# A change to a kernel

A Trainium2 kernel in raw Bass. Each change is traced through the code before it is run; then its result is given, and at the end why.

## The inputs

The reference program's inputs, by name, type and shape:

~~~text
x: float32 [4, 128, 128]
ctx_1024: float32 [4, 2048, 128]
mask_BxS2_bk0: bool [4, 2048]
L0_xattn_g1: float32 [128]
L0_xattn_b1: float32 [128]
L0_xattn_g2: float32 [128]
L0_xattn_b2: float32 [128]
L0_xattn_Wq: float32 [128, 1024]
L0_xattn_Wkv: float32 [128, 2048]
L0_xattn_Wout: float32 [1024, 128]
L0_attn_w_qkv: float32 [384, 128]
L0_attn_w_proj: float32 [128, 128]
L0_attn_b_proj: float32 [128]
L0_ffn_router_w: float32 [128, 8]
L0_ffn_expert_bias: float32 [8]
L0_ffn_w1: float32 [8, 128, 128]
L0_ffn_w2: float32 [8, 128, 128]
L0_ffn_w3: float32 [8, 128, 128]
L0_ffn_sw1: float32 [128, 128]
L0_ffn_sw2: float32 [128, 128]
L0_ffn_sw3: float32 [128, 128]
L1_attn_Wq: float32 [128, 128]
L1_attn_bq: float32 [128]
L1_attn_Wk: float32 [128, 128]
L1_attn_bk: float32 [128]
L1_attn_Wv: float32 [128, 128]
L1_attn_bv: float32 [128]
L1_attn_Wo: float32 [128, 128]
L1_attn_bo: float32 [128]
L1_attn_rel_bias: float32 [32, 16]
L1_attn_W1: float32 [128, 128]
L1_attn_b1: float32 [128]
L1_attn_W2: float32 [128, 128]
L1_attn_b2: float32 [128]
L1_ffn_shared_w1: float32 [256, 128]
L1_ffn_shared_w2: float32 [128, 256]
L1_ffn_expert_w1: float32 [8, 256, 128]
L1_ffn_expert_w2: float32 [8, 128, 256]
L1_ffn_router_w: float32 [8, 128]
L1_ffn_ln_gamma: float32 [128]
L1_ffn_ln_beta: float32 [128]
~~~

## The kernel

This version passes the check below. Parts that the changes do not touch are left out, as marked.

~~~python
from contextlib import ExitStack
import numpy as np
import concourse.bass as bass
from concourse import mybir
F32 = mybir.dt.float32
F32R = mybir.dt.float32r
BF16 = mybir.dt.bfloat16
U8 = mybir.dt.uint8
U32 = mybir.dt.uint32
ALU = mybir.AluOpType
ACT = mybir.ActivationFunctionType
AX = mybir.AxisListType
P = 128
B = 4
CTX = 2048
CT = CTX // P
KT = CT + 1
H, DH = 16, 64
NQ = 4
QH = H // NQ
QC = QH * P
PASSES = B * NQ
TILES = PASSES * KT
E = 8
FE = 2 * (E + 1)
HA = 16
NEG = 1.0e30
EPS = 1e-5
MAGIC = 1.5 * 2.0 ** 23
SETUP_SLOTS = ([[("wv", 0), ("wv", 1)], [("wv", 2), ("wv", 3)]]
               + [[("wvo", i), ("wvo", i + 1)] for i in range(0, 8, 2)]
               + [[("wT", 0), ("wT", 1)], [("wT", 2)]] + [[("bias", i)] for i in range(4)]
               + [[], [], [], [("scale", 0)], [("scale", 1)]] + [[("tern", i)] for i in range(27)]
               + [[("w1T", i), ("w2T", i)] for i in range(5)] + [[("store", 0)]])
TAIL_SLOTS = [
    [("ln", 0)], [("a_norm", 0)], [("a_hT", 0)], [("a_qkv", 0)], [("a_mask", 0)], [],
    [("a_s", 0), ("a_s", 1)], [("a_s", 2), ("a_s", 3), ("a_ln", 0)], [("a_ln", 1), ("a_soft", 0)],
    [("a_ln", 2), ("a_soft", 1)], [("a_ln", 3), ("a_soft", 2)], [("a_soft", 3)], [],
    [("a_pv", 0)], [("a_oT", 0)], [("a_proj", 0), ("ln", 1)],
    [("f_norm", 0)], [("f_hT", 0)], [("f_log", 0), ("f_h", 0)], [("f_h", 1), ("f_h", 2)], [("f_h", 3), ("f_h", 4)],
    [("f_silu", 0)], [("f_pick", 0)], [("f_gate", 0)], [("f_y", 0), ("f_y", 1)], [("f_y", 2), ("ln", 2)],
    [("x_norm", 0), ("x_c", 0), ("x_c", 1)], [("x_c", 2), ("x_c", 3)], [("x_hT", 0)],
    [("x_s", 0), ("x_s", 1)], [("x_s", 2), ("x_s", 3)], [("x_exp", 0)], [("x_exp", 1), ("x_p", 0)],
    [("x_p", 1), ("x_p", 2)], [("x_p", 3)], [("x_o", 0), ("ln", 3)],
    [("e_norm", 0)], [("e_hT", 0)], [("e_qkv", 0)], [("e_turn", 0)], [("e_keys", 0)], [("e_v", 0)],
    [("e_s", 0), ("e_s", 1)], [("e_s", 2), ("e_s", 3), ("e_att", 0)], [("e_att", 1), ("e_p", 0)],
    [("e_att", 2), ("e_p", 1)], [("e_att", 3), ("e_p", 2)], [("e_p", 3)], [("e_o", 0)], [("e_back", 0)], [("e_oT", 0)],
    [("e_wo", 0), ("ln", 4)], [("e_norm", 1)], [("e_zT", 0)], [("e_f1", 0)], [("e_ff", 0), ("ln", 5)],
    [("e_norm", 2), ("ln", 6)], [("g_norm", 0)], [("g_hT", 0)], [("g_log", 0), ("g_h", 0)],
    [("g_h", 1), ("g_h", 2)], [("g_h", 3), ("g_h", 4)], [("g_silu", 0), ("g_pick", 0)],
    [("g_y", 0), ("g_y", 1)], [("g_y", 2), ("g_out", 0)]]
SETUP_STEPS = sum(SETUP_SLOTS, [])
TAIL_STEPS = sum(TAIL_SLOTS, [])
QUIET = {"scale", "tern", "store", "ln", "a_norm", "a_mask", "a_ln", "a_soft", "f_norm", "f_silu", "f_pick", "f_gate",
         "x_norm", "x_exp", "e_norm", "e_turn", "e_keys", "e_att", "e_back", "g_norm", "g_silu", "g_pick", "g_out"}
EARLY_FILLS = [("wk", i) for i in range(4)] + [("wq", i) for i in range(2)]
SETUP_FILLS = EARLY_FILLS + [s for s in SETUP_STEPS if s[0] not in QUIET]
TAIL_FILLS = [s for s in TAIL_STEPS if s[0] not in QUIET]
def setup_fill(name, i):
    return SETUP_FILLS.index((name, i)) + 1
def tail_fill(b, name, i=0):
    return len(SETUP_FILLS) + b * len(TAIL_FILLS) + TAIL_FILLS.index((name, i)) + 1
def key_steps(b):
    return [("key", b, i) for i in range(5)] + [("mask", b, i) for i in range(4)] + [("q", b, i) for i in range(2)]
def pass_steps(k):
    return ([("Q", k, i) for i in range(2)] + [("max", k, i) for i in range(4 * QH)] + [("lat", k, 0), ("mT", k, 0)])
def mx_slots(k):
    slots = [[] for _ in range(KT)]
    last = 11
    if k:
        slots[1], slots[2] = [("y", k - 1, 0)], [("y", k - 1, 1)]
    if k + 1 < PASSES:
        todo = pass_steps(k + 1)
        if (k + 1) % NQ == 0:
            todo = key_steps((k + 1) // NQ) + todo
        for j, step in enumerate(todo[:-1]):
            slots[j * last // len(todo[:-1])].append(step)
        slots[last].append(todo[-1])
    return slots
MX_ORDER = key_steps(0) + pass_steps(0)
for _k in range(PASSES):
    for _slot in mx_slots(_k):
        MX_ORDER += _slot
MX_ORDER += [("y", PASSES - 1, 0), ("y", PASSES - 1, 1)]
MX_NUMBER = {step: n for n, step in enumerate(MX_ORDER)}
FIRST_TAIL_SLOT = 3
def beside(slots, slot):
    first = FIRST_TAIL_SLOT if slots is TAIL_SLOTS else 0
    at = slot - first
    return slots[at] if 0 <= at < len(slots) else []
assert FIRST_TAIL_SLOT + len(TAIL_SLOTS) <= NQ * KT and len(SETUP_SLOTS) <= NQ * KT
LN_A, LN_F, LN_C, LN_E, LN_Z, LN_Z2, LN_G = range(7)
LNS = 7
def build(nc, A, out):
    with ExitStack() as ctx:
        def sb(name, shape, dt=F32):
            return ctx.enter_context(nc.sbuf_tensor(name, shape, dt))
        def psum(name, cols=512):
            return ctx.enter_context(nc.psum_tensor(name, [P, cols], F32))
        def sem(name):
            return ctx.enter_context(nc.semaphore(name))
        ps_s = [psum(f"ps_s{i}") for i in range(2)]
        ps_o = [psum(f"ps_o{i}") for i in range(2)]
        mxb = [psum(f"mx{i}") for i in range(2)]
        tlb = [psum(f"tl{i}") for i in range(2)]
        con = sb("con", [P, 2 * P + HA + 4 + E])
        ident = con[:, 0:P]
        causal = con[:, P:2 * P]
        hmask = con[:, 2 * P:2 * P + HA]
        gmask = con[:, 2 * P + HA:2 * P + HA + 4]
        iota = con[:, 2 * P + HA + 4:]
        identb = sb("identb", [P, P], BF16)
        onehot = sb("onehot", [32, 2 * P])
        relb = sb("relb", [32, HA])
        ones = sb("ones", [1, P])
        half = sb("half", [P, KT])
        wkT = sb("wkT", [P, 8, 2, P])
        wq2 = sb("wq2", [P, H * DH])
        wvo = sb("wvo", [P, H, 2, P + 1])
        wT = sb("wT", [P, 11, P])
        relB = sb("relB", [P, HA, P])
        rw0 = sb("rw0", [P, E])
        ebias = sb("ebias", [P, E])
# ... lines 124 to 129 left out
        tern_dram = nc.dram_tensor("ternary_weights", (2, P, FE * P), F32, kind="Internal").ap()
# ... lines 131 to 156 left out
        prob = sb("prob", [P, 3, QC])
        probh = sb("probh", [P, 3, QC], F32R)
        probl = sb("probl", [P, 3, QC], F32R)
# ... lines 160 to 171 left out
        qk, vk = small(6, 2), sb("vk", [P, 4, P])
        v9 = sb("v9", [P, HA, 9])
        s16 = sb("s16", [P, 2, HA])
        sc8 = sb("sc8", [P, 6, E])
        idx = sb("idx", [P, E], U32)
        idf = sb("idf", [P, E])
        st = sb("st", [P, 12])
        outT = ar[0][:, 0:512]
        outX = ar[0][:, 512:1024].rearrange("p (c t) -> p c t", c=HA)
        lst = sb("lst", [P, 6])
        lmv = sb("lmv", [P, 2])
        lve = sb("lve", [P, 1])
        lrs = sb("lrs", [P, 1])
        rc = sb("rc", [P, HA])
        tern = [sb("tern1", [P, 3, FE]), sb("tern2", [P, 3, E + 1])]
        fwa = ar[2].rearrange("p (w e n) -> p w e n", w=2, e=E + 1)
        fwb = ar[1][:, (E + 1) * P:].rearrange("p (e n) -> p e n", e=E + 1)
        w1T, w2T = (a.rearrange("p (t n) -> p t n", n=P) for a in (ar[1], ar[2]))
        d_con = sem("constants_loaded")
        d_w0 = sem("attention_weights_loaded")
        d_cols = sem("columns_loaded")
        d_wn = sem("square_weights_loaded")
        d_l1 = sem("ternary_sources_loaded")
        d_brd = sem("broadcast_biases_loaded")
        d_x = sem("latents_loaded")
        d_ctx = sem("context_loaded")
        d_fwa, d_fwb = sem("swiglu_in_loaded"), sem("swiglu_out_loaded")
        d_raw = sem("raw_context_loaded")
        d_tern = sem("ternary_stored")
        d_w1, d_w2 = sem("ternary_w1_loaded"), sem("ternary_w2_loaded")
        d_crow = sem("query_rows_fetched")
# ... lines 203 to 216 left out
        k_split = sem("keys_split")
        k_h = sem("high_part_done")
        k_mask = sem("mask_bias_ready")
        ln_var, ln_rstd = sem("variance_ready"), sem("rstd_ready")
        m_nm = sem("negmax_ready")
        m_rows = sem("lowered_rows_split")
        s_full = sem("scores_full")
        s_exp = sem("exp_done")
        s_ph = sem("prob_high_done")
        s_pl = sem("prob_low_done")
        s_pv = sem("pv_done")
        s_oc = sem("sums_evacuated")
        v_chain, a_chain, g_chain = sem("vector_chain"), sem("scalar_chain"), sem("pool_chain")
        t_ln = sem("tail_log_done")
        t_soft = sem("tail_softplus_done")
        t_mask = sem("tail_expanded")
        t_smx = sem("context_negmax_ready")
        t_sexp = sem("tail_exp_done")
        t_silu = sem("tail_silu_done")
# ... lines 236 to 243 left out
        def tile(k, i):
            return KT * k + i + 1
        def place(n):
            return (n - 1) // KT, (n - 1) % KT
        def mx_of(step):
            return mxb[MX_NUMBER[step] % 2]
        def mx_read(eng, step):
            eng.wait_ge(mx_full, MX_NUMBER[step] + 1)
        def mx_done(ins, step):
            return ins.then_inc(mx_free[MX_NUMBER[step] % 2], 1)
        def mx_wait_done(eng, step):
            n = MX_NUMBER[step]
            eng.wait_ge(mx_free[n % 2], n // 2 + 1)
        def tl_done(ins, fill):
            return ins.then_inc(tl_free[fill % 2], 1)
        def tl_wait_done(eng, fill):
            eng.wait_ge(tl_free[fill % 2], (fill + 1) // 2)
        def tail_read(eng, b, name, i=0):
            tl_wait_done(eng, tail_fill(b, name, i))
        def high_count(step):
            return 1 + [s for s in MX_ORDER if s[0] in ("key", "Q")].index(step)
        block = ctx.enter_context(nc.Block())
        def load_batch(sp, b):
            if b:
                sp.wait_ge(k_split, 5 * b)
                mx_wait_done(sp, ("key", b - 1, 4))
                sp.wait_ge(k_mask, 2 * b)
            sp.dma_start(xf[:, 0:CT, :], A["ctx_1024"][b].rearrange("(p t) d -> p t d", t=CT)).then_inc(d_ctx, 16)
            sp.dma_start(masku[:, :], A["mask_BxS2_bk0"][b].rearrange("(p t) -> p t", t=CT)).then_inc(d_ctx, 16)
            if b >= 3:
                sp.wait_ge(d_out, 16 * (b - 2))
            sp.dma_start(xs[:, b % 3, :], A["x"][b]).then_inc(d_x, 16)
        @block.sync
        def _(sp):
            for n, i in (("L0_xattn_g1", 0), ("L0_xattn_g2", 1), ("L0_xattn_b1", 2), ("L0_xattn_b2", 3)):
                sp.dma_start(cols[:, i:i + 1], A[n].rearrange("(p o) -> p o", o=1)).then_inc(d_cols, 16)
            sp.dma_start(con[:, :], A["con"]).then_inc(d_con, 16)
            load_batch(sp, 0)
            for n, i in (("L1_ffn_ln_gamma", 4), ("L1_ffn_ln_beta", 5), ("L1_attn_b1", 6)):
                sp.dma_start(cols[:, i:i + 1], A[n].rearrange("(p o) -> p o", o=1)).then_inc(d_brd, 16)
            sp.dma_start(onehot[:, :], A["onehot"]).then_inc(d_wn, 16)
            sp.dma_start(relb[:, :], A["L1_attn_rel_bias"]).then_inc(d_wn, 16)
            sp.dma_start(wn[:, 0:3, :], A["L0_attn_w_qkv"].rearrange("(s p) c -> p s c", p=P)).then_inc(d_wn, 16)
            for i, n in enumerate(("L0_attn_w_proj", "L1_attn_Wq", "L1_attn_Wk", "L1_attn_Wv", "L1_attn_Wo",
                                   "L1_attn_W1", "L1_attn_W2")):
                sp.dma_start(wn[:, 3 + i, :], A[n]).then_inc(d_wn, 16)
            sp.dma_start(wn[0:E, 10, :], A["L1_ffn_router_w"]).then_inc(d_wn, 16)
            sp.dma_start(rw0[:, :], A["L0_ffn_router_w"]).then_inc(d_brd, 16)
            for dst, n in ((ebias[:, :], "L0_ffn_expert_bias"), (bproj[:, :], "L0_attn_b_proj"), (bqkv[:, 0, :], "L1_attn_bq"),
                           (bqkv[:, 1, :], "L1_attn_bk"), (bqkv[:, 2, :], "L1_attn_bv"), (b_o[:, :], "L1_attn_bo"),
                           (b_2[:, :], "L1_attn_b2")):
                sp.dma_start(dst, A[n].partition_broadcast(P)).then_inc(d_brd, 16)
            def mx_step(step):
                name, k, i = step
                q = [a[0:1, k % 2, :, :, :].rearrange("o h v q -> o h (v q)").bitcast(F32) for a in (Qh, Ql)]
                if name == "max" and i == 2:
                    mx_wait_done(sp, ("Q", k, 0))
                    mx_wait_done(sp, ("Q", k, 1))
                    if k:
                        sp.wait_ge(m_rows, k)
                    for part in range(2):
                        sp.dma_start(crow[:, part, :, :].rearrange("h v q -> h (v q)"), q[part]).then_inc(d_crow, 16)
                elif name == "mT":
                    sp.wait_ge(m_rows, k + 1)
                    for part in range(2):
                        sp.dma_start(q[part], lrow[:, part, :, :].rearrange("h v q -> h (v q)").bitcast(F32)).then_inc(d_row, 16)
            def setup(name, i):
                if name == "wT" and i == 0:
                    tl_wait_done(sp, setup_fill("wvo", 7))
                    w1v = w1q.rearrange("p (t d) -> p t d", d=P)
                    sp.dma_start(w1v[:, 0:2 * E, :],
                                 A["L1_ffn_expert_w1"].rearrange("e (c p) d -> p (e c) d", p=P)).then_inc(d_l1, 16)
                    sp.dma_start(w1v[:, 2 * E:FE, :], A["L1_ffn_shared_w1"].rearrange("(c p) d -> p c d", p=P)).then_inc(d_l1, 16)
                    sp.dma_start(w2q[:, 0:2 * E * P].rearrange("p (e f) -> p e f", e=E),
                                 A["L1_ffn_expert_w2"].rearrange("e d f -> d e f")).then_inc(d_l1, 16)
                    sp.dma_start(w2q[:, 2 * E * P:], A["L1_ffn_shared_w2"]).then_inc(d_l1, 16)
                elif name == "store":
                    for j, (w, src) in enumerate((("w1T", w1q), ("w2T", w2q))):
                        tl_wait_done(sp, setup_fill(w, 4))
                        sp.dma_start(tern_dram[j], src).then_inc(d_tern, 16)
# ... lines 324 to 348 left out
            for n in range(1, TILES + 1):
# ... lines 350 to 355 left out
                for step in beside(SETUP_SLOTS if b == 0 else TAIL_SLOTS, KT * q + i):
                    setup(*step) if b == 0 else tail(b - 1, *step)
            for step in TAIL_STEPS:
                tail(B - 1, *step)
            sp.wait_ge(d_out, 16 * B)
        @block.tensor
        def _(pe):
            def tl_start(n):
                if n > 2:
                    tl_wait_done(pe, n - 2)
                return tlb[n % 2]
            def mm(o, l, r, start=True, stop=True):
                return pe.matmul(o, l, r, start=start, stop=stop)
            def setup(name, i):
                if name in QUIET:
                    return
                tl = tl_start(setup_fill(name, i))
                if name in ("wk", "wv"):
                    for j in range(2):
                        c = 2 * i + j + (8 if name == "wv" else 0)
                        last = mm(tl[:, 256 * j:256 * j + 256], wkv_sb[:, P * c:P * c + P],
                                  tt[:, :, :].rearrange("p v d -> p (v d)"))
                elif name == "wq":
                    last = mm(tl[:, :], tt[:, 1, :], wq_sb[:, 512 * i:512 * i + 512])
                elif name == "wvo":
                    if i == 0:
                        tl_wait_done(pe, setup_fill("wv", 3))
                    v, par, g = i // 4, i // 2 % 2, i % 2
                    for j in range(4):
                        c, r = 4 * g + j, 64 * par
                        last = mm(tl[:, P * j:P * j + P], wvT[r:r + 64, c, v, :], wout_sb[r:r + 64, c, :])
                elif name == "wT":
                    if i == 0:
                        pe.wait_ge(d_wn, 16 * 11)
                    for j in range(4 * i, min(4 * i + 4, 11)):
                        o = P * (j - 4 * i)
                        if j < 10:
                            last = pe.transpose(tl[:, o:o + P], wn[:, j, :], ident)
                        else:
                            last = pe.transpose(tl[:, o:o + E], wn[0:E, j, :], ident[0:E, 0:E])
                elif name == "bias":
                    for j in range(32):
                        k = 32 * i + j
                        last = mm(tl[:, HA * j:HA * j + HA], onehot[:, P - 1 - k:2 * P - 1 - k], relb[:, :])
                else:
                    pe.wait_ge(c_tern, 1)
                    w = w1q if name == "w1T" else w2q
                    for j in range(4 * i, min(4 * i + 4, FE)):
                        last = pe.transpose(tl[:, P * (j - 4 * i):P * (j - 4 * i) + P], w[:, P * j:P * j + P], ident)
                last.then_inc(tl_full, 1)
            def mx_step(step):
                name, k, i = step
                n = MX_NUMBER[step]
                mx = mx_of(step)
                if name == "key" and i == 0:
                    pe.wait_ge(k_one, k + 1)
                if name == "mask" and i == 0:
                    pe.wait_ge(k_mask, 2 * k + 2)
                    pe.wait_ge(c_id, 1)
                if name == "y" and i == 0:
                    pe.wait_ge(s_oc, 2 * k + 2)
                if name == "mT":
                    pe.wait_ge(m_nm, k + 1)
                if n > 1:
                    pe.wait_ge(mx_free[n % 2], n // 2)
                if name == "key":
                    for t in range(4 * i, min(4 * i + 4, KT)):
                        last = pe.transpose(mx[:, P * (t - 4 * i):P * (t - 4 * i) + P], xf[:, t, :], ident)
                elif name == "mask":
                    for j in range(4):
                        t = 4 * i + j
                        last = mm(mx[:, P * j:P * j + P], maskbb[:, t:t + 1].to_broadcast([P, P]), identb[:, :])
                elif name == "q":
                    for j in range(4):
                        c = 4 * i + j
                        last = mm(mx[:, P * j:P * j + P], wq2[:, P * c:P * c + P], latT[:, :])
                elif name == "Q":
                    for v in range(2):
                        for j in range(2):
                            c, r = 2 * (k % NQ) + j, 64 * i
                            o = 256 * v + P * j
                            last = mm(mx[:, o:o + P], wkT[r:r + 64, c, v, :], qT[r:r + 64, c, :])
                elif name == "max":
                    hh, c = divmod(i, 4)
                    last = mm(mx[:, :], Qh[:, k % 2, hh, 0, :], xTh[:, k // NQ % 2, 512 * c:512 * c + 512])
                elif name == "lat":
                    for hh in range(QH):
                        last = mm(mx[:, P * hh:P * hh + P], Qh[:, k % 2, hh, 1, :], xTh[:, k // NQ % 2, CTX:])
                elif name == "mT":
                    last = pe.transpose(mx[0:QH, 0:P], nm[:, :], ident)
                else:
                    for j in range(2):
                        hh = 2 * i + j
                        o = mx[:, (P + 1) * j:(P + 1) * (j + 1)]
                        mm(o, oc[:, P * hh:P * hh + P], wvo[:, QH * (k % NQ) + hh, 0, :], True, False)
                        last = mm(o, ol[:, P * hh:P * hh + P], wvo[:, QH * (k % NQ) + hh, 1, :], False, True)
                last.then_inc(mx_full, 1)
            def scores(n):
# ... lines 454 to 456 left out
                if i == 0:
                    pe.wait_ge(d_row, 32 * (k + 1))
                v = 0 if i < CT else 1
                qh, ql = (q[:, k % 2, :, v, :] for q in (Qh, Ql))
                kh, kl = (x[:, k // NQ % 2, P * i:P * i + P] for x in (xTh, xTl))
                o = ps_s[n % 2][:, :]
                mm(o, kh, ql, True, False)
                mm(o, kl, qh, False, False)
                mm(o, kh, qh, False, True).then_inc(s_full, 1)
            def values(n):
                k, i = place(n)
                pe.wait_ge(s_pl, n)
                if k % NQ == 0 and i % 4 == 0:
                    pe.wait_ge(k_split, 5 * (k // NQ) + i // 4 + 1)
                if i in (0, CT) and k:
                    pe.wait_ge(s_oc, 2 * k - 1 + (i == CT))
                first, stop = i in (0, CT), i in (CT - 1, CT)
                o = ps_o[i == CT][:, :]
                ph, pl = probh[:, n % 3, :], probl[:, n % 3, :]
                mm(o, xh[:, i, :], pl, first, False)
                mm(o, xl[:, i, :], ph, False, False)
                mm(o, xh[:, i, :], ph, False, stop).then_inc(s_pv, 1)
            def tail(b, name, i):
                if name in QUIET:
                    return
                tl = tl_start(tail_fill(b, name, i))
                if name == "a_hT":
                    pe.wait_ge(h_ready, 6 * b + 1)
                    last = pe.transpose(tl[:, 0:P], h, ident)
                elif name == "a_qkv":
                    tail_read(pe, b, "a_hT")
                    mm(tl[:, 0:P], wT[:, 0, :], hT)
                    mm(tl[:, P:2 * P], wT[:, 1, :], hT)
                    last = mm(tl[:, 2 * P:3 * P], hT, wT[:, 2, :])
                elif name == "a_s":
                    pe.wait_ge(t_mask, 8 * b + i + 1)
                    last = mm(tl[:, :], qk[:, P:2 * P], ar[2][:, 512 * i:512 * i + 512])
                elif name == "a_pv":
                    pe.wait_ge(t_mask, 8 * b + 8)
                    for n in range(HA):
                        last = mm(tl[:, 9 * n:9 * n + 9], ar[1][:, P * n:P * n + P], v9[:, n, :])
                elif name == "a_oT":
# ... lines 499 to 622 left out
        def _(act):
            chain = [0]
            def link(ins):
                chain[0] += 1
                ins.then_inc(a_chain, 1)
                act.wait_ge(a_chain, chain[0])
            def setup(name, i):
                if name in QUIET:
                    return
                act.wait_ge(tl_full, setup_fill(name, i))
                tl = tlb[setup_fill(name, i) % 2]
                if name in ("wk", "wv"):
                    dst = wkT if name == "wk" else wvT
                    ins = act.copy(dst[:, 2 * i:2 * i + 2, :, :].rearrange("p c v d -> p (c v d)"), tl[:, :])
                elif name == "wq":
                    ins = act.mul(wq2[:, 512 * i:512 * i + 512], tl[:, :], 1.0 / DH ** 0.5)
                elif name == "wvo":
                    v, par, g = i // 4, i // 2 % 2, i % 2
                    h0 = 8 * g + par
                    ins = act.copy(wvo[:, h0:h0 + 7:2, v, 0:P], tl[:, :].rearrange("p (j d) -> p j d", j=4))
                elif name == "wT":
                    if i < 2:
                        ins = act.copy(wT[:, 4 * i:4 * i + 4, :].rearrange("p s c -> p (s c)"), tl[:, :])
                    else:
                        act.copy(wT[:, 8:10, :].rearrange("p s c -> p (s c)"), tl[:, 0:256])
                        ins = act.copy(wT[:, 10, 0:E], tl[:, 256:256 + E])
                elif name == "bias":
                    ins = act.copy(relB[:, :, 32 * i:32 * i + 32], tl[:, :].rearrange("p (k h) -> p h k", h=HA))
                else:
                    m = P * min(4, FE - 4 * i)
                    ins = act.copy((w1q if name == "w1T" else w2q)[:, 512 * i:512 * i + m], tl[:, 0:m])
                tl_done(ins, setup_fill(name, i))
            def mx_step(step):
                name, k, i = step
                mx = mx_of(step)
                if name == "key":
                    c = slice(512 * i, 512 * i + P * min(4, KT - 4 * i))
                    mx_read(act, step)
                    act.copy(xTh[:, k % 2, c], mx[:, 0:c.stop - c.start]).then_inc(k_h, 1)
                elif name == "mask":
                    mx_read(act, step)
                    mx_done(act.copy(maskrow[:, 512 * i:512 * i + 512], mx[:, :]), step)
                elif name == "q":
                    mx_read(act, step)
                    mx_done(act.copy(qT[:, 4 * i:4 * i + 4, :].rearrange("p c q -> p (c q)"), mx[:, :]), step)
                elif name == "Q":
                    mx_read(act, step)
                    act.copy(Qh[:, k % 2, i:i + 3:2, :, :].rearrange("p j v q -> p v j q"), mx[:, :].rearrange("p (v j q) -> p v j q", v=2, j=2)).then_inc(k_h, 1)
            def expo(n):
                k, i = place(n)
                act.wait_ge(s_full, n)
                if n > 3:
                    act.wait_ge(s_pl, n - 3)
                act.activation(prob[:, n % 3, :], ps_s[n % 2][:, :], ACT.Exp,
                               bias=maskb[:, k // NQ % 2, i:i + 1]).then_inc(s_exp, 1)
            def high(n):
                act.wait_ge(s_exp, n)
                if n > 3:
                    act.wait_ge(s_pv, n - 3)
                act.copy(probh[:, n % 3, :], prob[:, n % 3, :]).then_inc(s_ph, 1)
            def sums(k, which):
                act.wait_ge(s_pv, tile(k, CT - 1 + which))
                if k:
                    mx_read(act, ("y", k - 1, 1))
                act.copy((oc, ol)[which][:, :], ps_o[which][:, :]).then_inc(s_oc, 1)
            def exp_set():
                act.preload_act_table_set("natural_log_exp_and_others")
            def tail(b, name, i):
                if name == "a_ln":
                    tail_read(act, b, "a_s", i)
                    s, t = (a[:, 512 * i:512 * i + 512] for a in (ar[0], ar[1]))
                    link(act.activation(t, s, ACT.Abs))
                    link(act.activation(t, t, ACT.Exp, scale=-1.0))
                    act.activation(t, t, ACT.Ln, bias=1.0).then_inc(t_ln, 1)
                elif name in ("f_log", "g_log"):
                    tail_read(act, b, name)
                    act.activation(sc8[:, 1, :], sc8[:, 0, :], ACT.Exp, bias=st[:, 0:1], accum_out=st[:, 1:2]).then_inc(t_sexp, 1)
                elif name == "f_silu":
                    tail_read(act, b, "f_h", 4)
                    act.activation(ar[1][:, 0:(E + 1) * P], ar[0][:, 0:(E + 1) * P], ACT.Silu).then_inc(t_silu, 1)
                    exp_set()
                elif name == "x_exp":
                    act.wait_ge(t_smx, b + 1)
                    for c in (2 * i, 2 * i + 1):
                        a = ar[0][:, 512 * c:512 * c + 512]
                        act.activation(a, a, ACT.Exp, bias=st[:, 0:1], accum_out=st[:, 8 + c:9 + c]).then_inc(t_sexp, 1)
                elif name == "e_s":
                    tl = tlb[tail_fill(b, name, i) % 2]
# ... lines 711 to 752 left out
        def _(dve):
            chain = [0]
            def link(ins):
                chain[0] += 1
                ins.then_inc(v_chain, 1)
                dve.wait_ge(v_chain, chain[0])
            def affine_matrices():
                dve.wait_ge(d_con, 16)
                dve.wait_ge(d_cols, 16 * 4)
                dve.wait_ge(c_pool, 1)
                for v in range(2):
                    link(dve.tensor_scalar(tt[:, v, :], ident, cols[:, v:v + 1], None, ALU.mult))
                    link(dve.tensor_copy(tt[:, v, 0:1], cols[:, 2 + v:3 + v]))
                    ins = dve.tensor_scalar(tt[0:1, v, 1:P], ones[0:1, 1:P], cols[0:1, v:v + 1], -1.0, ALU.mult, ALU.mult)
                    if v == 0:
                        link(ins)
                ins.then_inc(c_tt, 1)
            def setup(name, i):
                if name != "scale":
                    return
                dve.wait_ge(d_l1, 64)
                s3, w, width = ((tern[0], w1q, P), (tern[1], w2q, 2 * P))[i]
                link(dve.tensor_reduce(s3[:, 0, :], w.rearrange("p (t d) -> p t d", d=width), AX.X, ALU.add,
                                       apply_absolute_value=True))
                link(dve.tensor_scalar(s3[:, 0, :], s3[:, 0, :], 1.0 / width, 1e-5, ALU.mult, ALU.max))
                link(dve.reciprocal(s3[:, 1, :], s3[:, 0, :]))
                dve.tensor_scalar(s3[:, 2, :], s3[:, 0, :], -1.0, None, ALU.mult).then_inc(c_scale, 1)
            def key_stats(b, t):
                if t == 0:
                    dve.wait_ge(d_ctx, 32 * (b + 1))
                ins = dve.bn_stats(stats[:, t, :], xf[:, t, :])
                if t == CT - 1:
                    link(ins)
            def key_variance(b):
                for t in range(CT):
                    ins = dve.bn_aggr(mv[:, t, :], stats[:, t, :])
                link(ins)
                dve.tensor_scalar(veps[:, 0:CT], mv[:, 0:CT, 1], EPS, None, ALU.add).then_inc(k_var, 1)
            def key_normalise(b, t):
                if t == 0:
                    dve.wait_ge(k_rstd, 3 * b + 1)
                return dve.tensor_scalar(xf[:, t, :], xf[:, t, :], mv[:, t, 0:1], rstd[:, t:t + 1], ALU.subtract, ALU.mult)
# ... lines 795 to 807 left out
            def key_split(b, j):
                ts = slice(4 * j, min(4 * j + 4, KT))
                dve.wait_ge(k_one, b + 1)
                if b:
                    dve.wait_ge(s_pv, tile(NQ * b - 1, ts.stop - 1))
                link(dve.tensor_copy(xh[:, ts, :], xf[:, ts, :]))
                dve.tensor_tensor(xl[:, ts, :], xf[:, ts, :], xh[:, ts, :].bitcast(F32), ALU.subtract).then_inc(k_split, 1)
            def mx_step(step):
                name, k, i = step
                mx = mx_of(step)
                if name == "key":
                    dve.wait_ge(k_h, high_count(step))
                    c = slice(512 * i, 512 * i + P * min(4, KT - 4 * i))
                    if i == 4:
                        dve.tensor_copy(latT[:, :], mx[:, 0:P])
                    mx_done(dve.tensor_tensor(xTl[:, k % 2, c], mx[:, 0:c.stop - c.start], xTh[:, k % 2, c].bitcast(F32),
                                              ALU.subtract), step)
                elif name == "Q":
                    dve.wait_ge(k_h, high_count(step))
                    mx_done(dve.tensor_tensor(Ql[:, k % 2, i:i + 3:2, :, :].rearrange("p j v q -> p v j q"), mx[:, :].rearrange("p (v j q) -> p v j q", v=2, j=2),
                                              Qh[:, k % 2, i:i + 3:2, :, :].rearrange("p j v q -> p v j q").bitcast(F32), ALU.subtract), step)
                elif name == "max":
                    hh, c = divmod(i, 4)
                    mx_read(dve, step)
                    mx_done(dve.tensor_tensor_reduce(junk[:, MX_NUMBER[step] % 2, :], mx[:, :], maskrow[:, 512 * c:512 * c + 512], 1.0, -3.0e38,
                                                     ALU.add, ALU.max, mxs[:, hh, c:c + 1]), step)
                elif name == "lat":
                    mx_read(dve, step)
                    mx_done(dve.tensor_reduce(mxs[:, :, 4], mx[:, :].rearrange("p (h k) -> p h k", h=QH), AX.X, ALU.max), step)
                    mx_wait_done(dve, step)
                    mx_wait_done(dve, ("max", k, 4 * QH - 1))
                    dve.tensor_reduce(nm[:, :], mxs[:, :, :], AX.X, ALU.max, negate=True).then_inc(m_nm, 1)
                elif name == "mT":
                    mx_read(dve, step)
                    dve.wait_ge(d_crow, 32 * (k + 1))
                    link(dve.tensor_tensor(low_sum[:, :, :], crow[:, 0, :, :], crow[:, 1, :, :], ALU.add))
                    mx_done(dve.tensor_tensor(low_sum[:, :, :], low_sum[:, :, :],
                                              mx[0:QH, 0:P].unsqueeze(1).to_broadcast([QH, 2, P]), ALU.add), step)
                    mx_wait_done(dve, step)
                    if k:
                        dve.wait_ge(d_row, 32 * k)
                    link(dve.tensor_copy(lrow[:, 0, :, :], low_sum[:, :, :]))
                    dve.tensor_tensor(lrow[:, 1, :, :], low_sum[:, :, :], lrow[:, 0, :, :].bitcast(F32),
                                      ALU.subtract).then_inc(m_rows, 1)
                elif name == "y":
                    x = xs[:, k // NQ % 3, :]
                    y = mx[:, 0:2 * (P + 1)].rearrange("p (j c) -> p j c", j=2)
                    mx_read(dve, step)
                    link(dve.reciprocal(rl[:, :], y[:, :, P]))
                    link(dve.scalar_tensor_tensor(x, y[:, 0, 0:P], rl[:, 0:1], x, ALU.mult, ALU.add))
                    mx_done(dve.scalar_tensor_tensor(x, y[:, 1, 0:P], rl[:, 1:2], x, ALU.mult, ALU.add), step)
                    mx_wait_done(dve, step)
            def low(n):
                dve.wait_ge(s_ph, n)
                if n > 3:
                    dve.wait_ge(s_pv, n - 3)
                dve.tensor_tensor(probl[:, n % 3, :], prob[:, n % 3, :], probh[:, n % 3, :].bitcast(F32), ALU.subtract).then_inc(s_pl, 1)
            def stats_of(b, which, src, eps=EPS):
                link(dve.bn_stats(lst[:, :], src))
                link(dve.bn_aggr(lmv[:, :], lst[:, :]))
                dve.tensor_scalar(lve[:, :], lmv[:, 1:2], eps, None, ALU.add).then_inc(ln_var, 1)
            def norm(b, which, src, dst):
                dve.wait_ge(ln_rstd, LNS * b + which + 1)
                return dve.tensor_scalar(dst, src, lmv[:, 0:1], lrs[:, 0:1], ALU.subtract, ALU.mult)
            def tail(b, name, i):
                x = xs[:, b % 3, :]
                fill = None if name in QUIET else tail_fill(b, name, i)
                tl = fill and tlb[fill % 2]
                if fill and name != "e_s":
                    dve.wait_ge(tl_full, fill)
                def done(ins):
                    tl_done(ins, fill)
                    tl_wait_done(dve, fill)
                if name == "ln":
                    encoder = i in (LN_Z, LN_Z2)
                    stats_of(b, i, zt if encoder else x, 0.0 if encoder else EPS)
                elif name == "a_norm":
                    norm(b, LN_A, x, h).then_inc(h_ready, 1)
                elif name in ("a_hT", "f_hT", "x_hT", "e_hT", "e_zT"):
# ... lines 887 to 890 left out
                elif name == "a_s":
                    if b == 0 and i == 0:
                        dve.wait_ge(d_tern, 32)
                    done(dve.tensor_copy(ar[0][:, 512 * i:512 * i + 512], tl[:, :]))
                elif name == "a_soft":
                    dve.wait_ge(t_ln, 4 * b + i + 1)
                    s, t = (a[:, 512 * i:512 * i + 512] for a in (ar[0], ar[1]))
# ... lines 898 to 1025 left out
                key_normalise(0, t)
            key_latents(0, 0)
            key_latents(0, 1)
            for step in key_steps(0):
                mx_step(step)
            for step in pass_steps(0):
                mx_step(step)
            for j in range(5):
                key_split(0, j)
            low(1)
            for n in range(1, TILES + 1):
                k, i = place(n)
                if n + 1 <= TILES:
                    low(n + 1)
                for step in mx_slots(k)[i]:
                    mx_step(step)
                b, q = divmod(k, NQ)
                if b + 1 < B:
                    if q == 1 and i < CT:
                        key_stats(b + 1, i)
                    if q == 1 and i == CT:
                        key_variance(b + 1)
                    if q == 2 and i < CT:
                        key_normalise(b + 1, i)
                    if q == 2 and i == CT:
                        key_latents(b + 1, 0)
                        key_latents(b + 1, 1)
                    if q == 3 and i in (5, 9, 13):
                        key_split(b + 1, (i - 5) // 4)
                if b and q == 0 and i in (0, 1):
                    key_split(b, 3 + i)
                slot = KT * q + i
                for step in beside(SETUP_SLOTS if b == 0 else TAIL_SLOTS, slot):
                    setup(*step) if b == 0 else tail(b - 1, *step)
            for i in range(2):
                mx_step(("y", PASSES - 1, i))
# ... lines 1062 to 1064 left out
        def _(pool):
            chain = [0]
            def link(ins):
                chain[0] += 1
                ins.then_inc(g_chain, 1)
                pool.wait_ge(g_chain, chain[0])
            def mask(b):
                pool.wait_ge(d_ctx, 32 * (b + 1))
                if b > 1:
                    pool.wait_ge(s_exp, tile(NQ * (b - 1), -1))
                pool.tensor_scalar(maskb[:, b % 2, 0:CT], masku[:, :], -1.0, NEG, ALU.add, ALU.mult).then_inc(k_mask, 1)
                pool.tensor_scalar(maskbb[:, :], masku[:, :], -1.0, NEG, ALU.add, ALU.mult).then_inc(k_mask, 1)
            def key_power(b, which):
                pool.wait_ge(k_var, 3 * b + which + 1)
                c = slice(0, CT) if which == 0 else slice(CT, KT)
                pool.tensor_tensor(rstd[:, c], veps[:, c], half[:, c], ALU.pow).then_inc(k_rstd, 1)
            def key_ones(b):
                pool.wait_ge(k_xf, b + 1)
                pool.memset(xf[:, :, 0:1], 1.0).then_inc(k_one, 1)
            def setup(name, t):
                if name != "tern":
                    return
                pool.wait_ge(c_scale, 2)
                s3, w, width, j = (tern[0], w1q, P, t) if t < FE else (tern[1], w2q, 2 * P, t - FE)
                a = w[:, width * j:width * j + width]
                s, inv, neg = (s3[:, c, j:j + 1] for c in range(3))
                link(pool.tensor_scalar(a, a, inv, MAGIC, ALU.mult, ALU.add))
                link(pool.tensor_scalar(a, a, -MAGIC, s, ALU.add, ALU.mult))
                ins = pool.tensor_scalar(a, a, s, neg, ALU.min, ALU.max)
                link(ins) if t < 26 else ins.then_inc(c_tern, 1)
            def power(b, which):
                pool.wait_ge(ln_var, LNS * b + which + 1)
                pool.tensor_tensor(lrs[:, :], lve[:, :], half[:, 0:1], ALU.pow).then_inc(ln_rstd, 1)
            def tail(b, name, i):
                if name == "ln":
                    power(b, i)
                elif name == "a_mask":
                    tail_read(pool, b, "a_qkv")
                    if b == 0:
                        pool.wait_ge(d_tern, 32)
                    for c in range(0, HA, 4):
                        pool.tensor_tensor(ar[2][:, P * c:P * c + 512].rearrange("p (h q) -> p h q", h=4),
                                           qk[:, 0:P].unsqueeze(1).to_broadcast([P, 4, P]),
                                           hmask[:, c:c + 4].unsqueeze(2).to_broadcast([P, 4, P]), ALU.mult).then_inc(t_mask, 1)
                elif name == "a_soft":
                    sp, pm = (a[:, 512 * i:512 * i + 512].rearrange("p (h q) -> p h q", h=4) for a in (ar[0], ar[1]))
                    pool.wait_ge(t_soft, 4 * b + i + 1)
                    link(pool.tensor_tensor(pm, sp, causal.unsqueeze(1).to_broadcast([P, 4, P]), ALU.mult))
                    pool.tensor_tensor(pm, pm, sp, ALU.mult).then_inc(t_mask, 1)
                elif name == "e_keys":
                    pool.wait_ge(e_kt, b + 1)
                    for n4 in range(4):
                        c = 512 + P * n4
                        pool.tensor_tensor(ar[2][:, 512 * n4:512 * n4 + 512].rearrange("p (g k) -> p g k", g=4),
                                           ar[1][:, c:c + P].unsqueeze(1).to_broadcast([P, 4, P]),
                                           gmask.unsqueeze(2).to_broadcast([P, 4, P]), ALU.mult).then_inc(e_kx, 1)
            pool.memset(ones[:, :], 1.0).then_inc(c_pool, 1)
            pool.memset(half[:, :], -0.5)
            for j in range(2):
                pool.memset(maskb[:, j, CT:KT], 0.0)
            pool.memset(v9[:, :, 8:9], 1.0)
            link(pool.memset(wvo[:, :, :, P:P + 1], 0.0))
            link(pool.memset(wvo[0:1, :, :, P:P + 1], 1.0))
            mask(0)
            for which in range(3):
                key_power(0, which)
            key_ones(0)
            for n in range(1, TILES + 1):
                k, i = place(n)
                b, q = divmod(k, NQ)
                if b + 1 < B:
                    if q == 1 and i == CT:
                        mask(b + 1)
                        key_power(b + 1, 0)
                    if q == 2 and i == CT:
                        key_power(b + 1, 1)
                        key_power(b + 1, 2)
                        key_ones(b + 1)
                slot = KT * q + i
                for step in beside(SETUP_SLOTS if b == 0 else TAIL_SLOTS, slot):
                    setup(*step) if b == 0 else tail(b - 1, *step)
            for step in TAIL_STEPS:
                tail(B - 1, *step)
_INS = ['x', 'ctx_1024', 'mask_BxS2_bk0', 'L0_xattn_g1', 'L0_xattn_b1', 'L0_xattn_g2', 'L0_xattn_b2', 'L0_xattn_Wq',
        'L0_xattn_Wkv', 'L0_xattn_Wout', 'L0_attn_w_qkv', 'L0_attn_w_proj', 'L0_attn_b_proj', 'L0_ffn_router_w',
        'L0_ffn_expert_bias', 'L0_ffn_w1', 'L0_ffn_w2', 'L0_ffn_w3', 'L0_ffn_sw1', 'L0_ffn_sw2', 'L0_ffn_sw3',
        'L1_attn_Wq', 'L1_attn_bq', 'L1_attn_Wk', 'L1_attn_bk', 'L1_attn_Wv', 'L1_attn_bv', 'L1_attn_Wo', 'L1_attn_bo',
        'L1_attn_rel_bias', 'L1_attn_W1', 'L1_attn_b1', 'L1_attn_W2', 'L1_attn_b2', 'L1_ffn_shared_w1',
        'L1_ffn_shared_w2', 'L1_ffn_expert_w1', 'L1_ffn_expert_w2', 'L1_ffn_router_w', 'L1_ffn_ln_gamma',
        'L1_ffn_ln_beta']
def constants():
    con = np.zeros((P, 2 * P + HA + 4 + E), np.float32)
    con[:, 0:P] = np.eye(P)
    con[:, P:2 * P] = np.triu(np.ones((P, P)))
    p = np.arange(P)
    con[p, 2 * P + p // 8] = np.float32(8 ** -0.5)
    con[p, 2 * P + HA + p // 32] = 1.0
    con[:, 2 * P + HA + 4:] = np.arange(E)
    n = -(np.arange(2 * P) - (P - 1))
    far = np.maximum(np.abs(n), 1).astype(np.float32) / np.float32(8)
    large = 8 + (np.log(far) / np.float32(np.log(16.0)) * np.float32(8)).astype(np.int32)
    bucket = (n < 0) * 16 + np.where(np.abs(n) < 8, np.abs(n), np.minimum(large, 15))
    onehot = np.zeros((32, 2 * P), np.float32)
    onehot[bucket, np.arange(2 * P)] = 1.0
    return con, onehot
def kernel(**inputs):
# ... lines 1171 to 1174 left out
    con, onehot = constants()
    given = {name: np.ascontiguousarray(inputs[name]) for name in _INS}
    given.update(con=con, onehot=onehot)
    arrays, aps = {}, {}
    for name, a in given.items():
        arrays[f"in_{name}"] = a
        aps[name] = nc.dram_tensor(f"in_{name}", a.shape, _mybir.dt.from_np(a.dtype), kind="ExternalInput").ap()
    out = nc.dram_tensor("out_x", (B, P, P), F32, kind="ExternalOutput").ap()
# ... lines 1183 to 1186 left out
~~~

## The check

Each version is built for the chip and then run in the instruction-level simulator with its race detector on. The run must end, and the outputs must be finite and agree with the reference within bounds. A version can fail by a data race, a semaphore race, a deadlock, NaN or inf, wrong values, a read of memory that it has not written, or a refusal by the build. The simulator fills memory that was never written with NaN and refuses most reads of bytes that still belong to an earlier tile.

## Change 1, to the kernel above

~~~diff
--- before.py
+++ after.py
@@ -29,7 +29,7 @@
 MAGIC = 1.5 * 2.0 ** 23
 SETUP_SLOTS = ([[("wv", 0), ("wv", 1)], [("wv", 2), ("wv", 3)]]
                + [[("wvo", i), ("wvo", i + 1)] for i in range(0, 8, 2)]
-               + [[("wT", 0), ("wT", 1)], [("wT", 2)]] + [[("bias", i)] for i in range(4)]
+               + [[("wT", 0), ("wT", 1)], [("rel", 0), ("wT", 2)], []] + [[("bias", i)] for i in range(4)]
                + [[], [], [], [("scale", 0)], [("scale", 1)]] + [[("tern", i)] for i in range(27)]
                + [[("w1T", i), ("w2T", i)] for i in range(5)] + [[("store", 0)]])
 TAIL_SLOTS = [
@@ -51,7 +51,7 @@
     [("g_y", 0), ("g_y", 1)], [("g_y", 2), ("g_out", 0)]]
 SETUP_STEPS = sum(SETUP_SLOTS, [])
 TAIL_STEPS = sum(TAIL_SLOTS, [])
-QUIET = {"scale", "tern", "store", "ln", "a_norm", "a_mask", "a_ln", "a_soft", "f_norm", "f_silu", "f_pick", "f_gate",
+QUIET = {"rel", "scale", "tern", "store", "ln", "a_norm", "a_mask", "a_ln", "a_soft", "f_norm", "f_silu", "f_pick", "f_gate",
          "x_norm", "x_exp", "e_norm", "e_turn", "e_keys", "e_att", "e_back", "g_norm", "g_silu", "g_pick", "g_out"}
 EARLY_FILLS = [("wk", i) for i in range(4)] + [("wq", i) for i in range(2)]
 SETUP_FILLS = EARLY_FILLS + [s for s in SETUP_STEPS if s[0] not in QUIET]
@@ -83,6 +83,8 @@
         MX_ORDER += _slot
 MX_ORDER += [("y", PASSES - 1, 0), ("y", PASSES - 1, 1)]
 MX_NUMBER = {step: n for n, step in enumerate(MX_ORDER)}
+def on_pool(n):
+    return n % 2 == 1
 FIRST_TAIL_SLOT = 3
 def beside(slots, slot):
     first = FIRST_TAIL_SLOT if slots is TAIL_SLOTS else 0
@@ -110,8 +112,11 @@
         gmask = con[:, 2 * P + HA:2 * P + HA + 4]
         iota = con[:, 2 * P + HA + 4:]
         identb = sb("identb", [P, P], BF16)
-        onehot = sb("onehot", [32, 2 * P])
-        relb = sb("relb", [32, HA])
+        onehot = sb("onehot", [96, 2 * P])
+        onehotb = sb("onehotb", [96, 2 * P], BF16)
+        relb = sb("relb", [96, 2, HA])
+        relparts = sb("relparts", [96, 2, HA], BF16)
+        relb3 = sb("relb3", [96, HA], BF16)
         ones = sb("ones", [1, P])
         half = sb("half", [P, KT])
         wkT = sb("wkT", [P, 8, 2, P])
@@ -190,6 +195,8 @@
         d_con = sem("constants_loaded")
         d_w0 = sem("attention_weights_loaded")
         d_cols = sem("columns_loaded")
+        d_rel = sem("position_bias_loaded")
+        c_rel = sem("position_bias_split")
         d_wn = sem("square_weights_loaded")
         d_l1 = sem("ternary_sources_loaded")
         d_brd = sem("broadcast_biases_loaded")
@@ -223,7 +230,7 @@
         s_full = sem("scores_full")
         s_exp = sem("exp_done")
         s_ph = sem("prob_high_done")
-        s_pl = sem("prob_low_done")
+        s_pl = [sem("prob_low_done_even"), sem("prob_low_done_odd")]
         s_pv = sem("pv_done")
         s_oc = sem("sums_evacuated")
         v_chain, a_chain, g_chain = sem("vector_chain"), sem("scalar_chain"), sem("pool_chain")
@@ -260,6 +267,14 @@
             eng.wait_ge(tl_free[fill % 2], (fill + 1) // 2)
         def tail_read(eng, b, name, i=0):
             tl_wait_done(eng, tail_fill(b, name, i))
+        def low(eng, n):
+            eng.wait_ge(s_ph, n)
+            if n > 3:
+                eng.wait_ge(s_pv, n - 3)
+            eng.tensor_tensor(probl[:, n % 3, :], prob[:, n % 3, :], probh[:, n % 3, :].bitcast(F32),
+                              ALU.subtract).then_inc(s_pl[n % 2], 1)
+        def low_wait_done(eng, n):
+            eng.wait_ge(s_pl[n % 2], (n + 1) // 2)
         def high_count(step):
             return 1 + [s for s in MX_ORDER if s[0] in ("key", "Q")].index(step)
         block = ctx.enter_context(nc.Block())
@@ -281,13 +296,14 @@
             load_batch(sp, 0)
             for n, i in (("L1_ffn_ln_gamma", 4), ("L1_ffn_ln_beta", 5), ("L1_attn_b1", 6)):
                 sp.dma_start(cols[:, i:i + 1], A[n].rearrange("(p o) -> p o", o=1)).then_inc(d_brd, 16)
-            sp.dma_start(onehot[:, :], A["onehot"]).then_inc(d_wn, 16)
-            sp.dma_start(relb[:, :], A["L1_attn_rel_bias"]).then_inc(d_wn, 16)
             sp.dma_start(wn[:, 0:3, :], A["L0_attn_w_qkv"].rearrange("(s p) c -> p s c", p=P)).then_inc(d_wn, 16)
             for i, n in enumerate(("L0_attn_w_proj", "L1_attn_Wq", "L1_attn_Wk", "L1_attn_Wv", "L1_attn_Wo",
                                    "L1_attn_W1", "L1_attn_W2")):
                 sp.dma_start(wn[:, 3 + i, :], A[n]).then_inc(d_wn, 16)
             sp.dma_start(wn[0:E, 10, :], A["L1_ffn_router_w"]).then_inc(d_wn, 16)
+            for j in range(3):
+                sp.dma_start(onehot[32 * j:32 * j + 32, :], A["onehot"]).then_inc(d_rel, 16)
+                sp.dma_start(relb[32 * j:32 * j + 32, 0, :], A["L1_attn_rel_bias"]).then_inc(d_rel, 16)
             sp.dma_start(rw0[:, :], A["L0_ffn_router_w"]).then_inc(d_brd, 16)
             for dst, n in ((ebias[:, :], "L0_ffn_expert_bias"), (bproj[:, :], "L0_attn_b_proj"), (bqkv[:, 0, :], "L1_attn_bq"),
                            (bqkv[:, 1, :], "L1_attn_bk"), (bqkv[:, 2, :], "L1_attn_bv"), (b_o[:, :], "L1_attn_bo"),
@@ -386,7 +402,7 @@
                         last = mm(tl[:, P * j:P * j + P], wvT[r:r + 64, c, v, :], wout_sb[r:r + 64, c, :])
                 elif name == "wT":
                     if i == 0:
-                        pe.wait_ge(d_wn, 16 * 11)
+                        pe.wait_ge(d_wn, 16 * 9)
                     for j in range(4 * i, min(4 * i + 4, 11)):
                         o = P * (j - 4 * i)
                         if j < 10:
@@ -394,9 +410,11 @@
                         else:
                             last = pe.transpose(tl[:, o:o + E], wn[0:E, j, :], ident[0:E, 0:E])
                 elif name == "bias":
+                    if i == 0:
+                        pe.wait_ge(c_rel, 1)
                     for j in range(32):
                         k = 32 * i + j
-                        last = mm(tl[:, HA * j:HA * j + HA], onehot[:, P - 1 - k:2 * P - 1 - k], relb[:, :])
+                        last = mm(tl[:, HA * j:HA * j + HA], onehotb[:, P - 1 - k:2 * P - 1 - k], relb3[:, :])
                 else:
                     pe.wait_ge(c_tern, 1)
                     w = w1q if name == "w1T" else w2q
@@ -465,7 +483,7 @@
                 mm(o, kh, qh, False, True).then_inc(s_full, 1)
             def values(n):
                 k, i = place(n)
-                pe.wait_ge(s_pl, n)
+                low_wait_done(pe, n)
                 if k % NQ == 0 and i % 4 == 0:
                     pe.wait_ge(k_split, 5 * (k // NQ) + i // 4 + 1)
                 if i in (0, CT) and k:
@@ -672,7 +690,7 @@
                 k, i = place(n)
                 act.wait_ge(s_full, n)
                 if n > 3:
-                    act.wait_ge(s_pl, n - 3)
+                    low_wait_done(act, n - 3)
                 act.activation(prob[:, n % 3, :], ps_s[n % 2][:, :], ACT.Exp,
                                bias=maskb[:, k // NQ % 2, i:i + 1]).then_inc(s_exp, 1)
             def high(n):
@@ -857,11 +875,6 @@
                     link(dve.scalar_tensor_tensor(x, y[:, 0, 0:P], rl[:, 0:1], x, ALU.mult, ALU.add))
                     mx_done(dve.scalar_tensor_tensor(x, y[:, 1, 0:P], rl[:, 1:2], x, ALU.mult, ALU.add), step)
                     mx_wait_done(dve, step)
-            def low(n):
-                dve.wait_ge(s_ph, n)
-                if n > 3:
-                    dve.wait_ge(s_pv, n - 3)
-                dve.tensor_tensor(probl[:, n % 3, :], prob[:, n % 3, :], probh[:, n % 3, :].bitcast(F32), ALU.subtract).then_inc(s_pl, 1)
             def stats_of(b, which, src, eps=EPS):
                 link(dve.bn_stats(lst[:, :], src))
                 link(dve.bn_aggr(lmv[:, :], lst[:, :]))
@@ -1032,11 +1045,10 @@
                 mx_step(step)
             for j in range(5):
                 key_split(0, j)
-            low(1)
             for n in range(1, TILES + 1):
                 k, i = place(n)
-                if n + 1 <= TILES:
-                    low(n + 1)
+                if n + 1 <= TILES and not on_pool(n + 1):
+                    low(dve, n + 1)
                 for step in mx_slots(k)[i]:
                     mx_step(step)
                 b, q = divmod(k, NQ)
@@ -1082,6 +1094,17 @@
                 pool.wait_ge(k_xf, b + 1)
                 pool.memset(xf[:, :, 0:1], 1.0).then_inc(k_one, 1)
             def setup(name, t):
+                if name == "rel":
+                    pool.wait_ge(d_rel, 96)
+                    left = relb[:, 1, :]
+                    link(pool.tensor_copy(relparts[:, 0, :], relb[:, 0, :]))
+                    link(pool.tensor_tensor(left, relb[:, 0, :], relparts[:, 0, :], ALU.subtract))
+                    link(pool.tensor_copy(relparts[:, 1, :], left))
+                    link(pool.tensor_tensor(left, left, relparts[:, 1, :], ALU.subtract))
+                    for j in range(3):
+                        rows = slice(32 * j, 32 * j + 32)
+                        pool.tensor_copy(relb3[rows, :], relparts[rows, j, :] if j < 2 else left[rows, :])
+                    pool.tensor_copy(onehotb[:, :], onehot[:, :]).then_inc(c_rel, 1)
                 if name != "tern":
                     return
                 pool.wait_ge(c_scale, 2)
@@ -1129,8 +1152,11 @@
             for which in range(3):
                 key_power(0, which)
             key_ones(0)
+            low(pool, 1)
             for n in range(1, TILES + 1):
                 k, i = place(n)
+                if n + 1 <= TILES and on_pool(n + 1):
+                    low(pool, n + 1)
                 b, q = divmod(k, NQ)
                 if b + 1 < B:
                     if q == 1 and i == CT:
~~~

### Trace

1. The hunks in order.
- `SETUP_SLOTS`: `("rel", 0)` precedes `("wT", 2)`; an empty slot follows.
- `QUIET` gains `"rel"`.
- `on_pool(n)` is true for odd n.
- `onehot` becomes [96, 256], `relb` [96, 2, 16]; new bf16 `onehotb`, `relparts`, `relb3`.
- New semaphores `d_rel`, `c_rel`; `s_pl` becomes a pair.
- Shared `low(eng, n)` and `low_wait_done`.
- SP: two loads leave `d_wn`; six loads arrive on `d_rel`.
- PE: `d_wn` wait becomes `16 * 9`; `bias` waits on `c_rel` and reads `onehotb`, `relb3`.
- PE `values` and ACT `expo` use `low_wait_done`.
- DVE: own `low` and `low(1)` removed; even tiles only.
- Pool: the `rel` step, `low(pool, 1)`, odd tiles.

2. Slots. The count was 2+4+2+4+3+2+27+5+1 = 50 and is now 51, within `NQ * KT` = 68. Slots 0-1 are wv, 2-5 wvo, 6 wT 0 and 1, 7 rel with wT 2, 8 empty, 9-12 bias, 16-17 scale, 18-44 tern, 45-49 w1T/w2T, 50 store. With `"rel"` in `QUIET`, `SETUP_FILLS` keeps its entries and order, so the `tlb` parity and fill numbers stay. PE and ACT return on `QUIET`, DVE returns on `name != "scale"`, and SP's `setup` matches neither branch.

3. DMA counts. `d_wn` now receives the `w_qkv` load, seven square weights and the router: 9 loads, 144, equal to `16 * 9`. `d_rel` receives 3 × 2 loads, 96, and `pool.wait_ge(d_rel, 96)` is the full total, so no partial count can meet it. The old `bias` matmuls relied on `d_wn`; the new ones read only Pool's outputs, and the loaded tensors are read by Pool alone, after that wait.

4. The `s_pl` pair. Odd n increments `s_pl[1]` from Pool, even n increments `s_pl[0]` from DVE. The wait is `(n + 1) // 2`: n=1 wants odd 1, n=2 even 1, n=3 odd 2, n=137 odd 69, n=272 even 136. `TILES` is 16 × 17 = 272. Pool issues 1, then 3 to 271 (136 increments); DVE issues 2 to 272 (136). Each semaphore has one producer, and each count names exactly tile n.

5. Buffers of `low`. Does Pool touch a slot of three too early? It reads `prob` and `probh` after `s_ph` ≥ n; `high(n)` itself followed `s_exp` ≥ n. It writes `probl[:, n % 3, :]` after `s_pv` ≥ n−3, the PE's last read of that slot, and `values(n - 3)` had waited for `low(n - 3)` on the other engine. `expo(n)` overwrites `prob` after `low_wait_done(act, n - 3)`. `high(n)` overwrites `probh` after `s_pv` ≥ n−3, which lies after `low(n - 3)` read it. For n=4: DVE waits `s_pv` ≥ 1, `values(1)` waited odd ≥ 1 from Pool. The ring is closed on all three tensors.

6. What went with the removed DVE waits? DVE no longer waits on `s_ph` and `s_pv` for odd tiles. In trip n it has seen `s_pv` ≥ n−2 (n odd) or n−3 (n even), one tile less on even trips. The printed DVE writes carry their own waits: `key_split` waits on `s_pv` directly, `key_stats` on `d_ctx`, `mx_step` on `mx_read` or `k_h`. `xTl[:, k % 2, c]` follows `k_h` from ACT, and its last reader lies three passes back. `Ql[:, k % 2, ...]` follows `k_h`, which follows PE's `Q` matmuls. Parts of `tail`, `scores` and `key_latents` are left out and are not judged.

7. Deadlock? Pool now blocks in trip n (even) on `s_ph` ≥ n+1 and `s_pv` ≥ n−2, the same point at which DVE blocked before. `low(pool, 1)` stands after `mask(0)`, the three `key_power` calls and `key_ones(0)`, so everything tile 1 needs from Pool is issued first. Slot s of batch 0 is trip s+1: `rel` runs in trip 8 after `low(pool, 9)`, and PE waits for `c_rel` in trip 10. Neither `high(9)` nor `values(6)` depends on `c_rel`. For later Pool steps, `tern` in slot 18 needs `c_scale` 2 from DVE's slot 17, an earlier trip. `mask(b + 1)` and `key_power(b + 1, 0)` come in trip 34 (q=1, i=16) after `low(pool, 35)`; DVE's `key_variance` is in its own trip 34 and needs nothing from tile 35. The PE and ACT main loops are left out; no cycle appears in the printed lines.

8. Operands. `prob`, `probh`, `probl` are SBUF, so Pool never meets PSUM. The partition starts 0, 32, 64 match between source and destination. The matmul has K = 96 from partition 0, both operands bf16, M = 128, N = 16. `probl` as an `F32R` output is new for Pool. The Trainium skill does not say whether GpSimd may write float32r; the printed lines show no refusal, and this stays open as a risk. Growth in SBUF is about 0.7 KiB per partition.

9. Writers before readers in `rel`. `relb[:, 0, :]` is loaded on all 96 partitions. `relparts[:, 0, :]`, `left`, `relparts[:, 1, :]` and `left` again are each written under `link`, so every read follows a completed write. The three copies fill rows 0-31 with the high part, 32-63 with the middle, 64-95 with the remainder. `onehot` is repeated three times, so the contraction sums three bf16 parts, about 24 significant bits, and 0/1 is exact in bf16. The values hold.

10. What orders `relb3` before PE? The three copies are `pool.tensor_copy(relb3[rows, :], ...)` with no `then_inc` and no `link`. The only increment is `pool.tensor_copy(onehotb[:, :], onehot[:, :]).then_inc(c_rel, 1)`, on an instruction that writes `onehotb`. PE does `pe.wait_ge(c_rel, 1)` and reads `relb3[:, :]`. The question is whether completion of the fourth copy covers the three before it. The Trainium skill, "TensorE: Matmul & The Clock Gate", states that GpSimd is a strict FIFO per Q7 core. The Trainium skill, "GPSIMD Engine Reference", states that core k serves partitions 16k to 16k+15, starts the next instruction once it has finished its share of the previous one, and that an instruction completes only when all eight cores are done, with writes landed in SBUF. Its warning concerns one core reading what a different core wrote. Here cores 0-1, 2-3 and 4-5 write the three row blocks, and each of them then handles its own 16 partitions of the 96-partition `onehotb` copy. The increment therefore follows each core's share of `relb3`. The three copies write disjoint rows and read linked data on their own partitions.

11. Neighbours on Pool. `low` sits next to `rel`, `tern`, `mask`, `key_power` and the tail steps, which touch none of `prob`, `probh`, `probl`. Two consecutive Pool `low` calls, n and n+2, use slots n%3 and (n+2)%3, which differ. Contention with DVE for the shared port blocks one engine and costs only time.

12. Weighing. Counts, ring waits, first writers and values all close, and no fault is certain. The riskiest new access is PE's read of `relb3`, closed by `then_inc(c_rel, 1)` on the following `onehotb` copy together with `pe.wait_ge(c_rel, 1)`; a detector that credits only the incrementing instruction would report a race there. Second is the float32r output on Pool, a possible refusal by the build. The forecast is a pass.

Verdict before the run: it passes the check (chance of passing: 62 in 100).

### Result

The version failed with a data race.

~~~text
RaceCondition: Serialization hazard (Pool instruction with Q7 core 0 reading SBUF partitions 32-47 then Pool instruction with Q7 core 2 reading SBUF partitions 32-47): the earlier instruction is Pool instruction #29 and engine Pool is only synchronized with Pool instructions through #27 when the current instruction issues; two Q7 cores both reading, or both writing, the same 16 SBUF partitions at the same time can corrupt data and hang the Pool engine (seen on trn2 hardware). Make the Pool engine wait for the earlier instruction's completion before it issues the current one.
Earlier instruction:
I-10826 :  PL TensorCopy out=[dt.bfloat16@relb3_set+512:[[16, 32], [1, 16]]] in=[dt.bfloat16@relparts_set+1040:[[32, 32], [1, 16]]] 
Current instruction:
I-10828 :  PL TensorCopy out=[dt.bfloat16@onehotb_set:[[256, 96], [1, 256]]] in=[dt.float32@onehot_set:[[256, 96], [1, 256]]]  update:S[position_bias_split]++1
~~~

## Trying a fix

The earlier instruction is the `j = 1` copy of `rel`: `relb3_set+512` is row 32 at 16 elements a row, and `relparts_set+1040` is row 32, middle part. The current one is the `onehotb` copy over 96 partitions. Q7 cores count from an operand's start partition, so core 0 serves partitions 32-47 in the first and core 2 serves them in the second. Step 10 wrongly gave that block to cores 2-3 both times. Pool is synchronized through #27, the last linked subtraction; the `relb3` copies carry no `link`. The `j = 2` copy has the same fault: core 0 on 64-79, later core 4. Pool must wait for these copies before issuing `onehotb`; linking the loop's copy covers both. The other printed Pool operands start at partition 0.

~~~diff
--- before.py
+++ after.py
@@ -1104,5 +1104,5 @@
                     for j in range(3):
                         rows = slice(32 * j, 32 * j + 32)
-                        pool.tensor_copy(relb3[rows, :], relparts[rows, j, :] if j < 2 else left[rows, :])
+                        link(pool.tensor_copy(relb3[rows, :], relparts[rows, j, :] if j < 2 else left[rows, :]))
                     pool.tensor_copy(onehotb[:, :], onehot[:, :]).then_inc(c_rel, 1)
                 if name != "tern":
~~~

Each `relb3` copy now raises `g_chain` and Pool waits for it before the next instruction, so core 0 has left partitions 32-47 and 64-79 before cores 2 and 4 reach them. The `c_rel` increment then follows all three writes as well. `link` counts at build time, so later chain values stay consistent, and the waits depend only on Pool. The remaining risk is a later fault in the tile split or in left-out lines that this early stop hid. Chance of passing: 85 in 100.

The patched version passed the check.

The pass confirms that waiting for the `relb3` copies closes the reported hazard and that nothing else in the change fails the check; the patched version was not run on a chip. The patch cures the fault and keeps the whole change. The waits after the first two copies order more than the fault needs, since the three copies have disjoint rows; one wait after the third was not tried.

## Why change 1 failed

The message gives the rule: two Q7 cores must not both read, or both write, the same 16 partitions at once, even in different tensors. Cores are counted from the operand's start partition, so two instructions keep a partition block on one core only when their operands have equal starts. Before the change, the printed Pool operands all started at partition 0, which kept every block on one core.

The trace in hindsight. Step 10 asked only what orders `relb3` before PE and used a fixed mapping, "cores 0-1, 2-3 and 4-5 write the three row blocks". That is false: each of the three copies runs on cores 0-1. For the `onehotb` copy, which starts at partition 0, the mapping is right. `rows = slice(32 * j, 32 * j + 32)` prints the starts 32 and 64, directly ahead of a copy from partition 0 with no wait. Step 8 compared those starts only between source and destination; step 11 compared Pool neighbours by tensor, not by partition range.

Step 12's two risks were not the fault. The patched version keeps the float32r output on Pool and passes, so the build accepts it. PE's read of `relb3` was not the pair reported; the patch orders it too, so neither run shows whether it would be reported without those waits.

Step 6's "three passes back" for `xTl` is four: it is written in pass 4b−1 and last read in pass 4b−5.

To carry over. When a change adds a GpSimd compute instruction, or drops a wait between two, compare the start partition and range of each operand with those of every Pool compute instruction not separated from it by a completion wait. Two reads, or two writes, that put different cores on the same 16 partitions need that wait, even in different tensors.
